# A change to a kernel

A Trainium2 kernel in Tile for eight cores. Each change is traced through the code before it is run; then its result is given, and at the end why.

## The inputs

From the reference program:

~~~python
kernel_name = 'mk_macaron_d1_jaxref_r4_499d14'
~~~

The reference program's inputs, by name, type and shape, before any split over the cores:

~~~text
L0_attn_x: bfloat16 [16, 512, 256]
L0_attn_norm_w: bfloat16 [256]
L0_attn_norm_b: bfloat16 [256]
L0_attn_Win: bfloat16 [256, 1024]
L0_attn_conv_w: bfloat16 [512, 1, 4]
L0_attn_conv_b: bfloat16 [512]
L0_attn_dt_w: bfloat16 [512, 512]
L0_attn_dt_b: bfloat16 [512]
L0_attn_A_log: bfloat16 [512, 64]
L0_attn_D: bfloat16 [512]
L0_attn_Bp: bfloat16 [512, 64]
L0_attn_Cp: bfloat16 [512, 64]
L0_attn_Wout: bfloat16 [512, 256]
L0_ffn_kernel: bfloat16 [256, 256]
L0_ffn_bias: bfloat16 [256]
L0_ffn_a: bfloat16 [256, 16]
L0_ffn_b: bfloat16 [16, 256]
~~~

## The kernel

This version passes the check below. Parts that the changes do not touch are left out, as marked.

~~~python
from contextlib import ExitStack
from concourse import bass, mybir
BF = mybir.dt.bfloat16
F32 = mybir.dt.float32
I32 = mybir.dt.int32
ALU = mybir.AluOpType
AF = mybir.ActivationFunctionType
ET = mybir.EngineType
AX = mybir.AxisListType
P = 128
NB = 2
T = 512
NT = NB * T
DM = 256
DI = 512
NS = 64
# ... lines 17 to 24 stand in the diff
MAGIC = 12582912.0
HALF = (slice(0, 64), slice(64, 128))
def input_shard_spec():
    return {"L0_attn_x": (("core_a", "core_b", "hbm"), None, None)}
def kernel(tc, ins, outs):
    nc = tc.nc
    V, S, G, PE = nc.vector, nc.scalar, nc.gpsimd, nc.tensor
    x = ins["L0_attn_x"]
    w = {k[len("L0_attn_"):] if k.startswith("L0_attn_") else k[len("L0_"):]: v for k, v in ins.items()}
    out = outs[0]
    with ExitStack() as top:
        cp = top.enter_context(tc.sbuf_pool(name="const", bufs=1))
# ... lines 37 to 43 stand in the diff
        weff = cp.tile([P, 2, DM], BF, name="weff")
        hbias = cp.tile([1, DM], BF, name="hbias")
        wout = cp.tile([P, 4, DM], BF, name="wout")
        x1 = cp.tile([P, NJ, DM], F32, name="x1")
        szT = cp.tile([P, 4, NT], BF, name="szT")
        xsDT = cp.tile([P, 4, NT], BF, name="xsDT")
        uts = [cp.tile([P, DI], BF, name=f"u{j}") for j in range(NJ)]
        bct = cp.tile([P, NJ, 2 * NS], BF, name="bct")
# ... lines 52 to 58 stand in the diff
                            pattern=[[step, n]], channel_multiplier=cm)
        ep = top.enter_context(tc.sbuf_pool(name="decay", bufs=2))
        dp = top.enter_context(tc.sbuf_pool(name="dd", bufs=2))
        bp = top.enter_context(tc.sbuf_pool(name="bwin", bufs=3))
        cbp = top.enter_context(tc.sbuf_pool(name="cbd", bufs=2))
        bwin, dds, es, ys, cbds = {}, {}, {}, {}, {}
        def prep_half(hb, eng):
            j, hh = divmod(hb, 2)
            bw = bp.tile([P, 32, 64], BF, name="bw")
            eng.tensor_tensor(bw[:], id64[:, hh * 32:hh * 32 + 32].unsqueeze(2).to_broadcast([P, 32, 64]),
                              bct[:, j, 0:NS].unsqueeze(1).to_broadcast([P, 32, 64]), ALU.mult)
            bwin[hb] = bw
        def prep_cw(hb, eng):
            hh = hb % 2
            flat = cw[hh][:].rearrange("p a b -> p (a b)")
            dst = bass.AP(flat.tensor, flat.offset + 32 * hh, [list(flat.ap[0]), [65, 32]])
            eng.tensor_copy(dst, ct[:, hb * 32:hb * 32 + 32])
        def prep_cb(j, eng):
# ... lines 77 to 100 stand in the diff
                psM = pre.enter_context(tc.psum_pool(name="psM", bufs=4))
                xa = [pp.tile([P, 4, DM], BF, name=f"xa{jh}") for jh in range(2)]
                def load_x(jh):
                    for b in range(NB):
                        nc.sync.dma_start(out=xa[jh][HALF[b]],
                                          in_=x[b, jh * 256:(jh + 1) * 256].rearrange("(j t) m -> t j m", t=64))
                kw = pp.tile([P, 2, DM], BF, name="kw")
                S.dma_start(out=kw[:], in_=w["ffn_kernel"][:, :].rearrange("(k p) f -> p k f", p=P))
                load_x(0)
                la = pp.tile([P, 2, 16], BF, name="la")
                S.dma_start(out=la[:], in_=w["ffn_a"][:, :].rearrange("(k p) f -> p k f", p=P))
                lb = pp.tile([16, DM], BF, name="lb")
                S.dma_start(out=lb[:], in_=w["ffn_b"][:, :])
                bias_raw = pp.tile([1, DM], BF, name="bias_raw")
                S.dma_start(out=bias_raw[:], in_=w["ffn_bias"][:].unsqueeze(0))
                win = pp.tile([P, 2, 2 * DI], BF, name="win")
                winr = w["Win"][:, :].rearrange("(k p) f -> p k f", p=P)
                nc.sync.dma_start(out=win[:, :, 0:DI], in_=winr[:, :, 0:DI])
                load_x(1)
                al = pp.tile([P, 8, NS], BF, name="al")
                for h in range(2):
                    S.dma_start(out=al[HALF[h]], in_=w["A_log"][:, :].rearrange("(k p) f -> p k f", p=64))
                vr = pp.tile([16, P], BF, name="vr")
                for i, nm in enumerate(("conv_b", "dt_b", "D")):
                    nc.sync.dma_start(out=vr[4 * i:4 * i + 4, :], in_=w[nm][:].rearrange("(k p) -> k p", p=P))
                nc.sync.dma_start(out=vr[12:14, :], in_=w["norm_w"][:].rearrange("(k p) -> k p", p=P))
                nc.sync.dma_start(out=vr[14:16, :], in_=w["norm_b"][:].rearrange("(k p) -> k p", p=P))
                cvr = pp.tile([4, P * 4], BF, name="cvr")
                nc.sync.dma_start(out=cvr[:], in_=w["conv_w"][:, 0, :].rearrange("(k p) f -> k (p f)", p=P))
                dtw = pp.tile([P, 4, DI], BF, name="dtw")
                nc.sync.dma_start(out=dtw[:], in_=w["dt_w"][:, :].rearrange("(k p) f -> p k f", p=P))
                bcw = pp.tile([P, 4, 2 * NS], BF, name="bcw")
                nc.sync.dma_start(out=bcw[:, :, 0:NS], in_=w["Bp"][:, :].rearrange("(k p) f -> p k f", p=P))
# ... lines 134 to 193 stand in the diff
                def ln1_apply(jh):
                    pt = psT.tile([P, 1024], BF, name="pt")
                    for jj in range(4):
                        j = jh * 4 + jj
                        V.tensor_scalar(xn[jh][:, jj, :], xa[jh][:, jj, :], mv[:, j, 0:1], rs[:, j:j + 1], ALU.subtract, ALU.mult)
                        for k in range(2):
                            PE.transpose(pt[:, (k * 4 + jj) * P:(k * 4 + jj + 1) * P], xn[jh][:, jj, k * P:(k + 1) * P], ident[:])
                    S.activation(xnT[jh][:], pt[:].rearrange("p (k j c) -> p k j c", k=2, j=4), AF.Copy)
# ... lines 202 to 255 stand in the diff
                        V.tensor_scalar(xn[jh][:, jj, :], x1[:, j, :], mv2[:, j, 0:1], rs2[:, j:j + 1], ALU.subtract, ALU.mult)
                        for k in range(2):
# ... lines 258 to 288 stand in the diff
                        for k in range(2):
                            PE.matmul(pm[:], lhsT=win[:, k, d * P:(d + 1) * P], rhs=hT[jh][:, k, :], start=(k == 0), stop=(k == 1))
                        dst = xp[jh][:, d, :, 3:259].rearrange("p b (j t) -> p j b t", t=64)
                        if d % 2 == 0:
                            V.tensor_copy(dst, split_b(pm[:]))
                        else:
                            S.activation(dst, split_b(pm[:]), AF.Copy)
                    if jh == 0:
                        G.tensor_copy(xp[1][:, :, :, 0:3], xp[0][:, :, :, 256:259])
                def conv(jh):
                    for d in range(4):
                        pm = psM.tile([P, 512], F32, name="pm")
                        for k in range(4):
                            PE.matmul(pm[:], lhsT=dg[:, d, k, :],
                                      rhs=xp[jh][:, d, :, k:k + 256].rearrange("p b (j t) -> p j b t", t=64),
                                      start=(k == 0), stop=(k == 3))
                        S.activation(xsT[:, d, tok(jh)], pm[:], AF.Silu, bias=vv[:, d:d + 1])
                def dtproj(jh):
                    for d in range(4):
                        pm = psM.tile([P, 512], F32, name="pm")
# ... lines 309 to 327 stand in the diff
                        j = jh * 4 + jj
                        for k in range(4):
                            PE.matmul(pm[:, jj * P:(jj + 1) * P], lhsT=xsT[:, k, j * P:(j + 1) * P], rhs=bcw[:, k, :],
                                      start=(k == 0), stop=(k == 3))
                    V.tensor_copy(bct[:, jh * 4:jh * 4 + 4, :], pm[:].rearrange("p (j f) -> p j f", j=4))
                    pm = psM.tile([P, 512], F32, name="pm")
                    for b in range(NB):
                        for k in range(4):
# ... lines 336 to 377 stand in the diff
                yp = scan.enter_context(tc.psum_pool(name="y", bufs=2))
                def outer(t, p):
                    h = hp.tile([P, 512], F32, name="h")
                    n = PIECES[p]
                    for s in range(2):
                        PE.matmul(h[HALF[s], :n], lhsT=bwin[t // 32][HALF[s], t % 32, :],
                                  rhs=uts[t // 64][HALF[s], OFFS[p]:OFFS[p + 1]],
                                  start=True, stop=(t == 0), skip_group_check=True)
                    return h
                def ymm(t, g):
                    j = t // 64
                    if t % 64 == 0:
                        ys[j] = yp.tile([P, DI], F32, name="y")
                        for s in range(2):
                            PE.matmul(ys[j][HALF[1 - s], :], lhsT=cbds[j][HALF[s], :], rhs=uts[j][HALF[s], :],
                                      start=True, stop=False, skip_group_check=True)
                    if g is not None:
                        for s in range(2):
                            PE.matmul(ys[j][HALF[1 - s], :], lhsT=cw[(t // 32) % 2][HALF[s], t % 32, :], rhs=g[HALF[s], :],
                                      start=False, stop=(t % 64 == 63), skip_group_check=True)
                    if t % 64 == 63:
                        S.activation(uts[j][:], ys[j][:], AF.Copy)
# ... lines 400 to 408 stand in the diff
                        g = gp.tile([P, DI], BF, name="g")
                        for p in range(3):
                            n = PIECES[p]
                            V.tensor_tensor(g[:, OFFS[p]:OFFS[p + 1]], hs[p][:, :n], es[k][:, r, OFFS[p]:OFFS[p + 1]], ALU.mult)
                            if t < T - 1:
                                h = nxt
                                for s in range(2):
                                    PE.matmul(h[HALF[s], :n], lhsT=id64[HALF[s], :], rhs=g[HALF[s], OFFS[p]:OFFS[p + 1]],
                                              start=False, stop=True, skip_group_check=True)
                                hs[p] = h
                                tn, pn = (t, p + 1) if p < 2 else (t + 1, 0)
                                if tn < T - 1:
# ... lines 421 to 433 stand in the diff
                        if t >= T - TB + 2 and t < T - TB + 10:
                            d = t - (T - TB + 2)
                            S.activation(szT[:, d // 2, (d % 2) * 512:(d % 2 + 1) * 512], szT[:, d // 2, (d % 2) * 512:(d % 2 + 1) * 512], AF.Silu)
                        gprev = g
                    ymm(T - 1, gprev)
        with ExitStack() as post:
            qp = post.enter_context(tc.sbuf_pool(name="post", bufs=4))
            qs = post.enter_context(tc.sbuf_pool(name="posts", bufs=1))
            psA = post.enter_context(tc.psum_pool(name="psA", bufs=2))
            psB = post.enter_context(tc.psum_pool(name="psB", bufs=2))
            psC = post.enter_context(tc.psum_pool(name="psC", bufs=2))
            psD = post.enter_context(tc.psum_pool(name="psD", bufs=2))
            SEND = ((0, 1), (2, 3), (4, 5), (6,), (7,))
            mine = [qs.tile([P, len(js), DM], BF, name=f"mine{i}") for i, js in enumerate(SEND)]
            every = [qs.tile([P, 8, len(js) * DM], BF, name=f"every{i}") for i, js in enumerate(SEND)]
            yas, obs, x2s, x2ns, mvs = {}, {}, {}, {}, {}
            def s_gate(j):
                ya = psA.tile([P, 4, P], F32, name="ya")
                for d in range(4):
                    PE.matmul(ya[:, d, :], lhsT=uts[j][:, d * P:(d + 1) * P], rhs=perm[:], start=True, stop=False)
                    PE.matmul(ya[:, d, :], lhsT=ident[:], rhs=xsDT[:, d, j * P:(j + 1) * P], start=False, stop=True)
                yg = qp.tile([P, 4, P], BF, name="yg")
                V.tensor_tensor(yg[:], ya[:], szT[:, :, j * P:(j + 1) * P], ALU.mult)
                ob = psB.tile([P, DM], F32, name="ob")
                for d in range(4):
                    PE.matmul(ob[:], lhsT=yg[:, d, :], rhs=wout[:, d, :], start=(d == 0), stop=(d == 3))
                obs[j] = ob
            def s_norm(j):
                x2 = qp.tile([P, DM], F32, name="x2")
                V.tensor_add(x2[:], obs[j][:], x1[:, j, :])
                st3 = qp.tile([P, 6], F32, name="st3")
                mv3 = qp.tile([P, 2], F32, name="mv3")
                rs3 = qp.tile([P, 1], F32, name="rs3")
                V.bn_stats(st3[:], x2[:])
                V.bn_aggr(mv3[:], st3[:])
                V.tensor_scalar(rs3[:], mv3[:, 1:2], EPS, None, ALU.add)
                G.tensor_tensor(rs3[:], rs3[:], negh[:, 0:1], ALU.pow)
                x2s[j] = x2
                mvs[j] = (mv3, rs3)
# ... lines 473 to 479 stand in the diff
                x2T = qp.tile([P, 2, P], BF, name="x2T")
                S.activation(x2T[:], pt[:], AF.Copy)
                pf = psD.tile([P, DM], F32, name="pf")
                PE.matmul(pf[:], lhsT=ones[:], rhs=hbias[:], start=True, stop=False)
                for k in range(2):
                    PE.matmul(pf[:], lhsT=x2T[:, k, :], rhs=weff[:, k, :], start=False, stop=(k == 1))
                yas[j] = pf
            def s_out(j):
                i = next(i for i, js in enumerate(SEND) if j in js)
                V.tensor_add(mine[i][:, j - SEND[i][0], :], yas[j][:], x2s[j][:])
                return i if j == SEND[i][-1] else None
            with tc.collective(replica_groups=[list(range(8))], shared_outs=[e[:] for e in every], sems=len(SEND)) as cc:
                sent = []
                def send(i):
                    cc.remote_dma_broadcast_einops(every[i][:], mine[i][:].rearrange("p j f -> p (j f)"), remote_sem=cc.sems[i],
                                                   repeat="R p f -> S p R f")
                def receive(i):
                    cc.wait_inc(cc.sems[i], 16, acquire=[every[i][:]])
                    for jj, j in enumerate(SEND[i]):
                        for b in range(NB):
                            eng = nc.sync if b == 0 else S
                            eng.dma_start(out=out[b::2, j * 64:(j + 1) * 64, :].rearrange("r t m -> t r m"),
                                          in_=every[i][HALF[b], :, jj * DM:(jj + 1) * DM])
                for step in range(NJ + 3):
                    if 3 <= step:
                        i = s_out(step - 3)
                        if i is not None:
                            send(i)
                    if 2 <= step < NJ + 2:
                        s_ffn(step - 2)
                    if 1 <= step < NJ + 1:
                        s_norm(step - 1)
                    if step < NJ:
# ... lines 513 to 515 left out
~~~

## The check

Each version is built for the chip and then run in the instruction-level simulator with its race detector on. The run must end, and the outputs must be finite and agree with the reference within bounds. A version can fail by a data race, a semaphore race, a deadlock, NaN or inf, wrong values, a read of memory that it has not written, or a refusal by the build. The simulator fills memory that was never written with NaN and refuses most reads of bytes that still belong to an earlier tile. Tile gives a tile its slot at its first write; tiles of one tag take their slots in the order in which the code first writes them, while other ready work may be reordered; a deadlock over slots is found when the kernel is built.

## Change 1, to the kernel above

~~~diff
--- before.py
+++ after.py
@@ -17,8 +17,11 @@
 NJ = 8
 TB = 32
 NBLK = T // TB
-SL = 512 // TB
-NQ = 64 // SL
+BLOCKS = [(0, 8), (8, 8), (16, 16)] + [(t0, TB) for t0 in range(TB, T, TB)]
+LENS = (8, 16, 32)
+NQ = {n: n // 8 for n in LENS}
+UNITS = [(bi, i) for bi, (_, n) in enumerate(BLOCKS) for i in range(n)]
+LEAD = 16
 PIECES = (171, 171, 170)
 OFFS = (0, 171, 342, 512)
 EPS = 1e-5
@@ -37,7 +40,7 @@
         ident = cp.tile([P, P], BF, name="ident")
         id64 = cp.tile([P, 64], BF, name="id64")
         perm = cp.tile([P, P], BF, name="perm")
-        mask16 = cp.tile([P, SL], BF, name="mask16")
+        mask16 = cp.tile([P, 512 // TB], BF, name="mask16")
         negh = cp.tile([P, NJ], F32, name="negh")
         V.memset(negh[:], -0.5)
         ones = cp.tile([1, P], BF, name="ones")
@@ -52,7 +55,8 @@
         cb = cp.tile([P, NJ], F32, name="cb")
         ct = cp.tile([P, T], BF, name="ct")
         dtS = cp.tile([P, 8, T], BF, name="dtS")
-        aw = cp.tile([P, 8, NQ, NS], BF, name="aw")
+        aw = {n: cp.tile([P, 8, NQ[n], NS], BF, name=f"aw{n}") for n in (16, TB)}
+        masks = {}
         cw = [cp.tile([P, 32, 64], BF, name=f"cw{h}") for h in range(2)]
         def diag_from(dst, n, base, cm, step):
             G.affine_select(out=dst, in_=dst, compare_op=ALU.not_equal, fill=1.0, base=base,
@@ -77,24 +81,31 @@
             c = cbp.tile([P, 64], BF, name="cbd")
             eng.tensor_scalar(c[:], id64[:], cb[:, j:j + 1], None, ALU.mult)
             cbds[j] = c
-        def prep_dd(k, engs):
-            dd = dp.tile([P, 8, SL, TB], BF, name="dd")
+        def prep_dd(bi, engs):
+            t0, n = BLOCKS[bi]
+            c = 512 // n
+            dd = dp.tile([P, 8, 512], BF, name="dd")
             for e in range(8):
-                engs[e].tensor_tensor(dd[:, e], mask16[:].unsqueeze(2).to_broadcast([P, SL, TB]),
-                                      dtS[:, e, k * TB:(k + 1) * TB].unsqueeze(1).to_broadcast([P, SL, TB]), ALU.mult)
-            dds[k] = dd
+                m = masks[n][:].rearrange("p (c t) -> p c t", t=n) if n in masks else mask16[:].unsqueeze(2).to_broadcast([P, c, n])
+                engs[e].tensor_tensor(dd[:, e].rearrange("p (c t) -> p c t", t=n), m,
+                                      dtS[:, e, t0:t0 + n].unsqueeze(1).to_broadcast([P, c, n]), ALU.mult)
+            dds[bi] = dd
         with ExitStack() as work:
             ap = work.enter_context(tc.psum_pool(name="a", bufs=2))
-            def decay_unit(k, i):
-                if i == 0:
+            def decay_unit(bi, i):
+                t0, n = BLOCKS[bi]
+                c = 512 // n
+                k = t0 // TB
+                if t0 % TB == 0 and i == 0:
                     es[k] = ep.tile([P, TB, DI], BF, name="E")
-                e, q = divmod(i, NQ)
-                a = ap.tile([P, SL, TB], F32, name="a")
+                e, q = divmod(i, NQ[n])
+                a = ap.tile([P, 512], F32, name="a")
                 for s in range(2):
-                    PE.matmul(a[HALF[s]], lhsT=aw[HALF[1 - s], e, q, :], rhs=dds[k][HALF[1 - s], e],
+                    PE.matmul(a[HALF[s]], lhsT=aw[n][HALF[1 - s], e, q, :], rhs=dds[bi][HALF[1 - s], e],
                               start=True, stop=True, skip_group_check=True)
-                d0 = e * 64 + q * SL
-                S.activation(es[k][:, :, d0:d0 + SL].rearrange("p t d -> p d t"), a[:], AF.Exp)
+                d0 = e * 64 + q * c
+                S.activation(es[k][:, t0 % TB:t0 % TB + n, d0:d0 + c].rearrange("p t d -> p d t"),
+                             a[:].rearrange("p (d t) -> p d t", t=n), AF.Exp)
             with ExitStack() as pre:
                 pp = pre.enter_context(tc.sbuf_pool(name="pre", bufs=1))
                 psT = pre.enter_context(tc.psum_pool(name="psT", bufs=2))
@@ -134,60 +145,47 @@
                 nc.sync.dma_start(out=bcw[:, :, NS:2 * NS], in_=w["Cp"][:, :].rearrange("(k p) f -> p k f", p=P))
                 nc.sync.dma_start(out=win[:, :, DI:2 * DI], in_=winr[:, :, DI:2 * DI])
                 nc.sync.dma_start(out=wout[:], in_=w["Wout"][:, :].rearrange("(k p) f -> p k f", p=P))
-                G.memset(ident[:], 0.0)
-                diag_from(ident[:], P, 0, 1, -1)
-                G.memset(id64[:], 0.0)
-                diag_from(id64[:], 64, 0, 1, -1)
-                diag_from(id64[:], 64, -64, 1, -1)
-                G.memset(perm[:], 0.0)
-                diag_from(perm[:], P, -64, 1, -1)
-                diag_from(perm[:], P, 64, 1, -1)
-                V.memset(ones[:], 1.0)
-                for h in range(2):
-                    V.memset(cw[h][:], 0.0)
-                V.tensor_add(mask16[:], id64[:, 0:SL], id64[:, SL:2 * SL])
-                for q in range(2, NQ):
-                    V.tensor_add(mask16[:], mask16[:], id64[:, q * SL:(q + 1) * SL])
-                mq = pp.tile([P, NQ], F32, name="mq")
-                V.tensor_reduce(out=mq[:], in_=id64[:].rearrange("p (q r) -> p q r", r=SL), axis=AX.X, op=ALU.add)
-                kf = pp.tile([P, 2 * DM], F32, name="kf")
-                S.activation(kf[:], kw[:].rearrange("p k f -> p (k f)"), AF.Copy)
+                vv = pp.tile([P, 32], F32, name="vv")
                 am = pp.tile([P, 1], F32, name="am")
-                V.tensor_reduce(out=am[:], in_=kw[:].rearrange("p k f -> p (k f)"), axis=AX.X, op=ALU.max,
-                                apply_absolute_value=True)
                 amb = pp.tile([P, 1], BF, name="amb")
-                V.tensor_copy(amb[:], am[:])
-                pt = psT.tile([P, 1024], BF, name="pt")
-                PE.transpose(pt[0:1, 0:P], amb[:], ident[:])
                 g1 = pp.tile([1, 1], F32, name="g1")
-                V.reduce_max(out=g1[:], in_=pt[0:1, 0:P], axis=AX.X)
                 g1b = pp.tile([1, 1], BF, name="g1b")
-                V.tensor_copy(g1b[:], g1[:])
-                pm = psM.tile([P, 512], F32, name="pm")
-                PE.matmul(pm[:, 0:1], lhsT=ones[:], rhs=g1b[:], start=True, stop=True)
                 laT = pp.tile([16, 2, P], BF, name="laT")
-                pt = psT.tile([P, 1024], BF, name="pt")
-                for k in range(2):
-                    PE.transpose(pt[0:16, k * P:(k + 1) * P], la[:, k, :], ident[:])
-                S.activation(laT[:], pt[0:16, 0:2 * P].rearrange("p (k f) -> p k f", k=2), AF.Copy)
-                pl = psM.tile([P, 512], F32, name="pm")
-                for k in range(2):
-                    PE.matmul(pl[:, k * DM:(k + 1) * DM], lhsT=laT[:, k, :], rhs=lb[:], start=True, stop=True)
                 sc = pp.tile([P, 8], F32, name="sc")
                 mx, s0, shi, slo, inv, nh, nl, rr = (sc[:, i:i + 1] for i in range(8))
+                qc = pp.tile([P, 2 * DM], F32, name="qc")
+                qd = pp.tile([P, 2 * DM], F32, name="qd")
+                mq = {n: pp.tile([P, NQ[n]], F32, name=f"mq{n}") for n in (16, 32)}
+                aw[8] = pp.tile([P, 8, 1, NS], BF, name="aw8")
+                masks[8] = pp.tile([P, 512], BF, name="m8")
+                masks[16] = pp.tile([P, 512], BF, name="m16")
+                warm = pp.tile([P, 1], F32, name="warm")
                 st = pp.tile([P, NJ, 6], F32, name="st")
                 mv = pp.tile([P, NJ, 2], F32, name="mv")
                 rs = pp.tile([P, NJ], F32, name="rs")
                 xn = [pp.tile([P, 4, DM], BF, name=f"xn{jh}") for jh in range(2)]
                 xnT = [pp.tile([P, 2, 4, P], BF, name=f"xnT{jh}") for jh in range(2)]
+                hT = [t[:].rearrange("p k j c -> p k (j c)") for t in xnT]
                 st2 = pp.tile([P, NJ, 6], F32, name="st2")
                 mv2 = pp.tile([P, NJ, 2], F32, name="mv2")
                 rs2 = pp.tile([P, NJ], F32, name="rs2")
-                hT = [t[:].rearrange("p k j c -> p k (j c)") for t in xnT]
-                def ln1_stats(jh):
-                    for j in range(jh * 4, jh * 4 + 4):
-                        V.bn_stats(st[:, j, :], xa[jh][:, j % 4, :])
+                dg = pp.tile([P, 4, 4, P], BF, name="dg")
+                xp = [pp.tile([P, 4, NB, 259], BF, name=f"xp{jh}") for jh in range(2)]
+                xsT = xsDT
+                dtT = [pp.tile([P, 4, 512], BF, name=f"dtT{jh}") for jh in range(2)]
+                af = dtT[1][:].rearrange("p d t -> p (d t)")[:, 0:1024].bitcast(F32).rearrange("p (k s) -> p k s", k=8)
+                bcp = qc[:].rearrange("p (j s) -> p j s", j=NJ)
+                kwf = kw[:].rearrange("p k f -> p (k f)")
+                def tok(jh):
+                    return slice(jh * 512, (jh + 1) * 512)
+                def split_b(ap):
+                    return ap.rearrange("p (j b t) -> p j b t", b=NB, t=64)
+                def ln1_stats(jh, jjs):
+                    for jj in jjs:
+                        j = jh * 4 + jj
+                        V.bn_stats(st[:, j, :], xa[jh][:, jj, :])
                         V.bn_aggr(mv[:, j, :], st[:, j, :])
+                def ln1_rs(jh):
                     r = slice(jh * 4, jh * 4 + 4)
                     V.tensor_scalar(rs[:, r], mv[:, r, 1], EPS, None, ALU.add)
                     G.tensor_tensor(rs[:, r], rs[:, r], negh[:, r], ALU.pow)
@@ -202,54 +200,27 @@
                 def split(hi, lo, src):
                     V.tensor_single_scalar(hi.bitcast(I32), src.bitcast(I32), -4096, ALU.bitwise_and)
                     V.tensor_sub(lo, src, hi)
-                V.tensor_copy(mx, pm[:, 0:1])
-                V.tensor_scalar(s0, mx, 1.0 / 7.0, None, ALU.mult)
-                split(shi, slo, s0)
-                V.scalar_tensor_tensor(rr, shi, -7.0, mx, ALU.mult, ALU.add)
-                V.scalar_tensor_tensor(rr, slo, -7.0, rr, ALU.mult, ALU.add)
-                V.scalar_tensor_tensor(s0, rr, 1.0 / 7.0, s0, ALU.mult, ALU.add)
-                V.reciprocal(inv, s0)
-                split(shi, slo, s0)
-                V.tensor_scalar(nh, shi, -1.0, None, ALU.mult)
-                V.tensor_scalar(nl, slo, -1.0, None, ALU.mult)
-                qc = pp.tile([P, 2 * DM], F32, name="qc")
-                qd = pp.tile([P, 2 * DM], F32, name="qd")
-                ln1_stats(0)
-                V.tensor_scalar(qc[:], kf[:], inv, -0.5, ALU.mult, ALU.add)
-                V.tensor_scalar(qc[:], qc[:], MAGIC, MAGIC, ALU.add, ALU.subtract)
-                V.tensor_scalar(qc[:], qc[:], 0.5, None, ALU.add)
-                ln1_apply(0)
-                V.scalar_tensor_tensor(qd[:], qc[:], nh, kf[:], ALU.mult, ALU.add)
-                V.scalar_tensor_tensor(qd[:], qc[:], nl, qd[:], ALU.mult, ALU.add)
-                V.scalar_tensor_tensor(qd[:], qd[:], inv, qc[:], ALU.mult, ALU.add)
-                V.tensor_scalar(qd[:], qd[:], MAGIC, MAGIC, ALU.add, ALU.subtract)
-                V.tensor_scalar(qd[:], qd[:], -8.0, 7.0, ALU.max, ALU.min)
-                V.scalar_tensor_tensor(qd[:], qd[:], s0, pl[:], ALU.mult, ALU.add)
-                V.tensor_scalar(weff[:].rearrange("p k f -> p (k f)"), qd[:], 0.5, None, ALU.mult)
-                V.tensor_scalar(hbias[:], bias_raw[:], 0.5, None, ALU.mult)
-                def ffn1(jh):
-                    pms = []
-                    for jp in range(2):
-                        pm = psM.tile([P, 512], F32, name="pm")
-                        pms.append(pm)
-                        for i in range(2):
-                            jj = jp * 2 + i
-                            o = pm[:, i * DM:(i + 1) * DM]
-                            PE.matmul(o, lhsT=ident[:], rhs=xa[jh][:, jj, :], start=True, stop=False)
-                            PE.matmul(o, lhsT=ones[:], rhs=hbias[:], start=False, stop=False)
-                            for k in range(2):
-                                PE.matmul(o, lhsT=xnT[jh][:, k, jj, :], rhs=weff[:, k, :], start=False, stop=(k == 1))
-                        j = jh * 4 + jp * 2
-                        S.activation(x1[:, j:j + 2, :], pm[:].rearrange("p (j f) -> p j f", j=2), AF.Copy)
-                    return pms
-                def ln2(jh, pms):
-                    for jj in range(4):
-                        j = jh * 4 + jj
+                def ffn1(jh, jp):
+                    pm = psM.tile([P, 512], F32, name="pm")
+                    for i in range(2):
+                        jj = jp * 2 + i
+                        o = pm[:, i * DM:(i + 1) * DM]
+                        PE.matmul(o, lhsT=ident[:], rhs=xa[jh][:, jj, :], start=True, stop=False)
+                        PE.matmul(o, lhsT=ones[:], rhs=hbias[:], start=False, stop=False)
+                        for k in range(2):
+                            PE.matmul(o, lhsT=xnT[jh][:, k, jj, :], rhs=weff[:, k, :], start=False, stop=(k == 1))
+                    j = jh * 4 + jp * 2
+                    S.activation(x1[:, j:j + 2, :], pm[:].rearrange("p (j f) -> p j f", j=2), AF.Copy)
+                def ln2_stats(jh, jp):
+                    j0 = jh * 4 + jp * 2
+                    for j in range(j0, j0 + 2):
                         V.bn_stats(st2[:, j, :], x1[:, j, :])
+                    for j in range(j0, j0 + 2):
                         V.bn_aggr(mv2[:, j, :], st2[:, j, :])
-                    r = slice(jh * 4, jh * 4 + 4)
+                    r = slice(j0, j0 + 2)
                     V.tensor_scalar(rs2[:, r], mv2[:, r, 1], 1.0 + EPS, EPS * EPS, ALU.mult, ALU.add)
                     G.tensor_tensor(rs2[:, r], rs2[:, r], negh[:, r], ALU.pow)
+                def ln2_apply(jh):
                     pt = psT.tile([P, 1024], BF, name="pt")
                     for jj in range(4):
                         j = jh * 4 + jj
@@ -258,31 +229,6 @@
                             PE.transpose(pt[:, (k * 4 + jj) * P:(k * 4 + jj + 1) * P], xn[jh][:, jj, k * P:(k + 1) * P], ident[:])
                     S.activation(hT[jh][:, 0, :], pt[:, 0:512], AF.Identity, scale=vv[:, 12:13], bias=vv[:, 14:15])
                     V.tensor_scalar(hT[jh][:, 1, :], pt[:, 512:1024], vv[:, 13:14], vv[:, 15:16], ALU.mult, ALU.add)
-                pms0 = ffn1(0)
-                pt = psT.tile([P, 1024], BF, name="pt")
-                PE.transpose(pt[:, 0:16], vr[:], ident[0:16, 0:16])
-                for f in range(4):
-                    PE.transpose(pt[:, 16 + 4 * f:20 + 4 * f], cvr[:].rearrange("k (p f) -> k p f", f=4)[:, :, f], ident[0:4, 0:4])
-                vv = pp.tile([P, 32], F32, name="vv")
-                V.tensor_copy(vv[:], pt[:, 0:32])
-                ln1_stats(1)
-                ln1_apply(1)
-                ln2(0, pms0)
-                pms1 = ffn1(1)
-                dg = pp.tile([P, 4, 4, P], BF, name="dg")
-                for d in range(4):
-                    for k in range(4):
-                        V.tensor_scalar(dg[:, d, k, :], ident[:], vv[:, 16 + 4 * k + d:17 + 4 * k + d], None, ALU.mult)
-                af = kf[:].rearrange("p (k s) -> p k s", k=8)
-                S.activation(af, al[:], AF.Exp)
-                xp = [pp.tile([P, 4, NB, 259], BF, name=f"xp{jh}") for jh in range(2)]
-                V.memset(xp[0][:, :, :, 0:3], 0.0)
-                xsT = xsDT
-                dtT = [pp.tile([P, 4, 512], BF, name=f"dtT{jh}") for jh in range(2)]
-                def tok(jh):
-                    return slice(jh * 512, (jh + 1) * 512)
-                def split_b(ap):
-                    return ap.rearrange("p (j b t) -> p j b t", b=NB, t=64)
                 def inproj(jh):
                     for d in range(4):
                         pm = psM.tile([P, 512], F32, name="pm")
@@ -309,19 +255,22 @@
                         for k in range(4):
                             PE.matmul(pm[:], lhsT=dtw[:, k, d * P:(d + 1) * P], rhs=xsT[:, k, tok(jh)], start=(k == 0), stop=(k == 3))
                         S.activation(dtT[jh][:, d, :], pm[:], AF.Softplus, bias=vv[:, 4 + d:5 + d])
-                def dt_by_state(jh):
+                def dt_by_state(jh, eng):
                     for b in range(NB):
                         for g in range(2):
-                            V.tensor_copy(dtS[HALF[1 - b], g::2, jh * 256:(jh + 1) * 256].rearrange("p d (j t) -> p d j t", t=64),
-                                          dtT[jh][HALF[g], :, :].rearrange("p d (j b t) -> p d j b t", b=NB, t=64)[:, :, :, b, :])
-                def make_u(jh):
+                            eng.tensor_copy(dtS[HALF[1 - b], g::2, jh * 256:(jh + 1) * 256].rearrange("p d (j t) -> p d j t", t=64),
+                                            dtT[jh][HALF[g], :, :].rearrange("p d (j b t) -> p d j b t", b=NB, t=64)[:, :, :, b, :])
+                def make_u(jh, jj, eng):
+                    c = slice(jj * P, (jj + 1) * P)
+                    eng.tensor_tensor(dtT[jh][:, :, c], dtT[jh][:, :, c], xsT[:, :, jh * 512 + jj * P:jh * 512 + (jj + 1) * P], ALU.mult)
+                def u_by_token(jh, jj, on_act):
+                    pt = psT.tile([P, 1024], BF, name="pt")
                     for d in range(4):
-                        V.tensor_mul(dtT[jh][:, d, :], dtT[jh][:, d, :], xsT[:, d, tok(jh)])
-                    for j in range(jh * 4, jh * 4 + 4):
-                        pt = psT.tile([P, 1024], BF, name="pt")
-                        for d in range(4):
-                            PE.transpose(pt[:, d * P:(d + 1) * P], dtT[jh][:, d, (j % 4) * P:(j % 4 + 1) * P], ident[:])
-                        V.tensor_copy(uts[j][:], pt[:, 0:DI])
+                        PE.transpose(pt[:, d * P:(d + 1) * P], dtT[jh][:, d, jj * P:(jj + 1) * P], ident[:])
+                    if on_act:
+                        S.activation(uts[jh * 4 + jj][:], pt[:, 0:DI], AF.Copy)
+                    else:
+                        V.tensor_copy(uts[jh * 4 + jj][:], pt[:, 0:DI])
                 def make_bc(jh):
                     pm = psM.tile([P, 512], F32, name="pm")
                     for jj in range(4):
@@ -336,42 +285,143 @@
                             PE.matmul(pm[HALF[b], 0:256], lhsT=bcw[:, k, NS:2 * NS], rhs=split_b(xsT[:, k, tok(jh)])[:, :, b, :],
                                       start=(k == 0), stop=(k == 3))
                     V.tensor_copy(ct[:, jh * 256:(jh + 1) * 256], pm[:, 0:256])
-                inproj(0)
-                ln2(1, pms1)
-                conv(0)
-                inproj(1)
-                conv(1)
-                for q in range(NQ):
-                    V.tensor_scalar(aw[:, :, q, :], af, mq[:, q:q + 1], -1.0, ALU.mult, ALU.mult)
-                dtproj(0)
-                dt_by_state(0)
-                prep_dd(0, [V, V, V, V, V, V, G, G])
-                dtproj(1)
-                for i in range(8):
-                    decay_unit(0, i)
-                make_bc(0)
-                make_u(0)
-                prep_half(0, V)
-                prep_cw(0, G)
-                for i in range(8, 20):
-                    decay_unit(0, i)
-                make_bc(1)
-                bcp = qc[:].rearrange("p (j s) -> p j s", j=NJ)
-                V.tensor_mul(bcp, bct[:, :, 0:NS], bct[:, :, NS:2 * NS])
-                V.tensor_reduce(out=cb[:], in_=bcp, axis=AX.X, op=ALU.add)
-                prep_cb(0, V)
-                dt_by_state(1)
-                make_u(1)
-                for jh in range(2):
+                def make_cb(jh):
+                    js = slice(jh * 4, jh * 4 + 4)
+                    V.tensor_mul(bcp[:, js], bct[:, js, 0:NS], bct[:, js, NS:2 * NS])
+                    V.tensor_reduce(out=cb[:, js], in_=bcp[:, js], axis=AX.X, op=ALU.add)
+                def zproj(jh, d):
+                    pm = psM.tile([P, 512], F32, name="pm")
+                    for k in range(2):
+                        PE.matmul(pm[:], lhsT=win[:, k, DI + d * P:DI + (d + 1) * P], rhs=hT[jh][:, k, :], start=(k == 0), stop=(k == 1))
+                    if d % 2:
+                        V.tensor_copy(szT[:, d, tok(jh)], pm[:])
+                    else:
+                        S.activation(szT[:, d, tok(jh)], pm[:], AF.Copy)
+                with tc.manual_schedule(engines={ET.PE, ET.DVE, ET.Activation, ET.Pool}):
+                    V.memset(ones[:], 1.0)
+                    V.memset(xp[0][:, :, :, 0:3], 0.0)
+                    V.memset(warm[:], 0.0)
+                    G.memset(ident[:], 0.0)
+                    diag_from(ident[:], P, 0, 1, -1)
+                    G.memset(id64[:], 0.0)
+                    diag_from(id64[:], 64, 0, 1, -1)
+                    diag_from(id64[:], 64, -64, 1, -1)
+                    V.tensor_reduce(out=am[:], in_=kwf, axis=AX.X, op=ALU.max, apply_absolute_value=True)
+                    V.tensor_copy(amb[:], am[:])
+                    pt = psT.tile([P, 1024], BF, name="pt")
+                    PE.transpose(pt[0:1, 0:P], amb[:], ident[:])
+                    ln1_stats(0, (0, 1))
+                    V.reduce_max(out=g1[:], in_=pt[0:1, 0:P], axis=AX.X)
+                    V.tensor_copy(g1b[:], g1[:])
+                    pm = psM.tile([P, 512], F32, name="pm")
+                    PE.matmul(pm[:, 0:1], lhsT=ones[:], rhs=g1b[:], start=True, stop=True)
+                    ln1_stats(0, (2, 3))
+                    ln1_rs(0)
+                    pt = psT.tile([P, 1024], BF, name="pt")
+                    for k in range(2):
+                        PE.transpose(pt[0:16, k * P:(k + 1) * P], la[:, k, :], ident[:])
+                    S.activation(laT[:], pt[0:16, 0:2 * P].rearrange("p (k f) -> p k f", k=2), AF.Copy, scale=0.5)
+                    pl = psM.tile([P, 512], F32, name="pm")
+                    for k in range(2):
+                        PE.matmul(pl[:, k * DM:(k + 1) * DM], lhsT=laT[:, k, :], rhs=lb[:], start=True, stop=True)
+                    V.tensor_copy(mx, pm[:, 0:1])
+                    V.tensor_scalar(s0, mx, 1.0 / 7.0, None, ALU.mult)
+                    split(shi, slo, s0)
+                    V.scalar_tensor_tensor(rr, shi, -7.0, mx, ALU.mult, ALU.add)
+                    V.scalar_tensor_tensor(rr, slo, -7.0, rr, ALU.mult, ALU.add)
+                    V.scalar_tensor_tensor(s0, rr, 1.0 / 7.0, s0, ALU.mult, ALU.add)
+                    V.reciprocal(inv, s0)
+                    V.tensor_scalar(qc[:], kwf, inv, -0.5, ALU.mult, ALU.add)
+                    ln1_apply(0)
+                    split(shi, slo, s0)
+                    V.tensor_scalar(nh, shi, -1.0, None, ALU.mult)
+                    V.tensor_scalar(nl, slo, -1.0, None, ALU.mult)
+                    V.tensor_scalar(rr, s0, 0.5, None, ALU.mult)
+                    V.tensor_scalar(qc[:], qc[:], MAGIC, MAGIC, ALU.add, ALU.subtract)
+                    V.tensor_scalar(qc[:], qc[:], 0.5, None, ALU.add)
+                    V.scalar_tensor_tensor(qd[:], qc[:], nh, kwf, ALU.mult, ALU.add)
+                    V.scalar_tensor_tensor(qd[:], qc[:], nl, qd[:], ALU.mult, ALU.add)
+                    V.scalar_tensor_tensor(qd[:], qd[:], inv, qc[:], ALU.mult, ALU.add)
+                    V.tensor_scalar(qd[:], qd[:], MAGIC, MAGIC, ALU.add, ALU.subtract)
+                    V.tensor_scalar(qd[:], qd[:], -8.0, 7.0, ALU.max, ALU.min)
+                    V.scalar_tensor_tensor(weff[:].rearrange("p k f -> p (k f)"), qd[:], rr, pl[:], ALU.mult, ALU.add)
+                    pt = psT.tile([P, 1024], BF, name="pt")
+                    PE.transpose(pt[:, 0:16], vr[:], ident[0:16, 0:16])
+                    for f in range(4):
+                        PE.transpose(pt[:, 16 + 4 * f:20 + 4 * f], cvr[:].rearrange("k (p f) -> k p f", f=4)[:, :, f], ident[0:4, 0:4])
+                    S.activation(hbias[:], bias_raw[:], AF.Copy, scale=0.5)
+                    S.activation(vv[:], pt[:, 0:32], AF.Copy)
+                    S.activation(af, al[:], AF.Exp)
+                    S.activation(warm[:], warm[:], AF.Silu)
                     for d in range(4):
-                        pm = psM.tile([P, 512], F32, name="pm")
-                        for k in range(2):
-                            PE.matmul(pm[:], lhsT=win[:, k, DI + d * P:DI + (d + 1) * P], rhs=hT[jh][:, k, :], start=(k == 0), stop=(k == 1))
-                        V.tensor_copy(szT[:, d, tok(jh)], pm[:])
-                for d in range(4):
-                    V.tensor_scalar(xsT[:, d, :], xsT[:, d, :], vv[:, 8 + d:9 + d], None, ALU.mult)
-                for i in range(20, 8 * NQ):
-                    decay_unit(0, i)
+                        for k in range(4):
+                            S.activation(dg[:, d, k, :], ident[:], AF.Copy, scale=vv[:, 16 + 4 * k + d:17 + 4 * k + d])
+                    G.memset(perm[:], 0.0)
+                    diag_from(perm[:], P, -64, 1, -1)
+                    diag_from(perm[:], P, 64, 1, -1)
+                    ffn1(0, 0)
+                    ffn1(0, 1)
+                    ln1_stats(1, (0, 1, 2, 3))
+                    ln1_rs(1)
+                    ln2_stats(0, 0)
+                    ln2_stats(0, 1)
+                    ln1_apply(1)
+                    ln2_apply(0)
+                    ffn1(1, 0)
+                    ffn1(1, 1)
+                    for h in range(2):
+                        G.memset(cw[h][:], 0.0)
+                    inproj(0)
+                    ln2_stats(1, 0)
+                    ln2_stats(1, 1)
+                    ln2_apply(1)
+                    conv(0)
+                    inproj(1)
+                    conv(1)
+                    V.tensor_add(mask16[:], id64[:, 0:16], id64[:, 16:32])
+                    for q in range(2, 4):
+                        V.tensor_add(mask16[:], mask16[:], id64[:, q * 16:(q + 1) * 16])
+                    for n in (16, 32):
+                        V.tensor_reduce(out=mq[n][:], in_=id64[:].rearrange("p (q r) -> p q r", r=512 // n), axis=AX.X, op=ALU.add)
+                        for q in range(NQ[n]):
+                            V.tensor_scalar(aw[n][:, :, q, :], af, mq[n][:, q:q + 1], -1.0, ALU.mult, ALU.mult)
+                    V.tensor_scalar(aw[8][:, :, 0, :], af, -1.0, None, ALU.mult)
+                    G.tensor_copy(masks[8][:].rearrange("p (c t) -> p c t", t=8), id64[:].unsqueeze(2).to_broadcast([P, 64, 8]))
+                    G.tensor_tensor(masks[16][:].rearrange("p (c t) -> p c t", t=16), id64[:, 0:32].unsqueeze(2).to_broadcast([P, 32, 16]),
+                                    id64[:, 32:64].unsqueeze(2).to_broadcast([P, 32, 16]), ALU.add)
+                    dtproj(0)
+                    dt_by_state(0, V)
+                    prep_dd(0, [V] * 8)
+                    dtproj(1)
+                    for bi, i in UNITS[:8]:
+                        decay_unit(bi, i)
+                    make_bc(0)
+                    make_u(0, 0, V)
+                    prep_half(0, G)
+                    prep_cw(0, V)
+                    prep_dd(1, [V] * 8)
+                    u_by_token(0, 0, False)
+                    make_cb(0)
+                    prep_cb(0, V)
+                    for bi, i in UNITS[8:LEAD]:
+                        decay_unit(bi, i)
+                    prep_dd(2, [V] * 8)
+                    dt_by_state(1, G)
+                    for jj in range(1, 4):
+                        make_u(0, jj, G)
+                    for jj in range(1, 4):
+                        u_by_token(0, jj, jj == 2)
+                    make_bc(1)
+                    make_cb(1)
+                    for jj in range(4):
+                        make_u(1, jj, V)
+                    for jj in range(4):
+                        u_by_token(1, jj, jj % 2)
+                    for jh in range(2):
+                        for d in range(4):
+                            zproj(jh, d)
+                    for d in range(4):
+                        V.tensor_scalar(xsT[:, d, :], xsT[:, d, :], vv[:, 8 + d:9 + d], None, ALU.mult)
             with ExitStack() as scan:
                 gp = scan.enter_context(tc.sbuf_pool(name="g", bufs=4))
                 hp = scan.enter_context(tc.psum_pool(name="h", bufs=4))
@@ -400,9 +450,9 @@
                 with tc.manual_schedule(engines={ET.PE, ET.DVE, ET.Activation, ET.Pool}):
                     hs = [outer(0, p) for p in range(3)]
                     nxt = outer(1, 0)
-                    prep_dd(1, [G] * 8)
-                    decay_unit(1, 0)
+                    prep_dd(3, [G] * 8)
                     prep_half(1, G)
+                    made = LEAD
                     gprev = None
                     for t in range(1, T):
                         k, r = divmod(t, TB)
@@ -421,13 +471,16 @@
                                     nxt = outer(tn, pn)
                             if p == 0:
                                 ymm(t - 1, gprev)
-                            if p == 1 and k + 1 < NBLK:
-                                decay_unit(k + 1, r)
+                            if p == 1:
+                                goal = min(2 * TB, LEAD + (3 * t + 1) // 2) if t < TB else min(len(UNITS), TB + t + 1)
+                                while made < goal:
+                                    decay_unit(*UNITS[made])
+                                    made += 1
                         if r == 2 and k + 1 < NBLK:
                             prep_cw(k + 1, G)
                         if r == 2:
                             if k + 2 < NBLK:
-                                prep_dd(k + 2, [G] * 8)
+                                prep_dd(k + 4, [G] * 8)
                                 prep_half(k + 2, G)
                                 if k % 2 == 0:
                                     prep_cb((k + 2) // 2, G)
@@ -473,7 +526,9 @@
             def s_ffn(j):
                 mv3, rs3 = mvs[j]
                 x2n = qp.tile([P, DM], BF, name="x2n")
-                V.tensor_scalar(x2n[:], x2s[j][:], mv3[:, 0:1], rs3[:], ALU.subtract, ALU.mult)
+                nm3 = qp.tile([P, 1], F32, name="nm3")
+                V.scalar_tensor_tensor(nm3[:], mv3[:, 0:1], -1.0, rs3[:], ALU.mult, ALU.mult)
+                S.activation(x2n[:], x2s[j][:], AF.Identity, bias=nm3[:], scale=rs3[:])
                 pt = psC.tile([P, 2, P], BF, name="ptc")
                 for k in range(2):
                     PE.transpose(pt[:, k, :], x2n[:, k * P:(k + 1) * P], ident[:])
~~~

### Trace

1. The hunks, in order.
- Constants: `SL` goes. New are `BLOCKS` (18 blocks), `NQ` = {8:1, 16:2, 32:4}, `UNITS` and `LEAD = 16`.
- Const pool: `mask16` keeps 16 columns; `aw` becomes two tiles (16, 32); `masks` is a dict.
- `prep_dd`/`decay_unit`: indexed by block, with variable `n` and `c = 512 // n`; tags `dd` (2 slots), `E` (2), `a` (2 PSUM banks).
- Prologue: `kf` goes; `aw8`, `m8`, `m16`, `warm` are added; `af` becomes a view of `dtT[1]`; tiles are declared early.
- Quantisation, ffn1, ln2 and later stages are split and placed in a `manual_schedule`; some work moves to G or S.
- Scan: `prep_dd(3)`, a `made`/`goal` counter, `prep_dd(k + 4)`.
- Post: `s_ffn` normalises on ScalarE with the new tile `nm3`.

2. Block arithmetic. 8+8+16+15·32 = 512 units. For n=8, `e=i`, c=64, d0=64e. For n=16, i=31 does not occur; i=15 gives e=7, q=1, d0=448+32=480, columns 480:512. For n=32, i=31 gives e=7, q=3, d0=496. Each block fills all 512 columns of its rows. The 512-wide fp32 `a` is exactly one bank, and `(d t)` in `a` matches `(c t)` in `dd`.

3. Masks. n=8 uses `id64` (64 columns repeated 8 times). n=16 adds `id64[:, 0:32]` and `id64[:, 32:64]`, so column p%32; `mq[16]` sums groups of 32, giving 2 columns. n=32 uses `mask16` and 4 groups of 16. Product `aw·dd` therefore picks one channel `d` per column in each case. Values agree with the old scheme.

4. Does anything use `aw[8]`, `m8` or `m16` after `pre` closes? Blocks 0 and 1 are units 0–15, all emitted by `UNITS[:8]` and `UNITS[8:LEAD]`. `prep_dd(2)` uses `m16` inside `pre`. From block 3 on, `n in masks` is false and `mask16` serves. Closed.

5. `af` over `dtT[1]`: 1024 bf16 are 512 fp32, 8×64. It is written by `S.activation(af, al[:], AF.Exp)` and read by the three `aw` builds, all before `dtproj(0)` and `dtproj(1)`. The overwrite is a tracked WAR on one tile. Closed. `bcp` over `qc` likewise comes after the last quantisation read.

6. Quantisation. `rr` serves the refinement of `s0`, then becomes `0.5*s0`; `laT` carries 0.5, so `weff = qd*rr + pl` equals half the former sum. `kwf` in bf16 has the same values as the removed fp32 copy. `hbias` is halved on S before `ffn1`. Closed.

7. First reads in the new order. `vv` is filled from `pt[:, 0:32]`, whose 16 + 4·4 columns are all transposed before. `dg`, `ln2_apply` and `conv` follow `vv`. `xp[0]` pads are memset first; `xp[1]` pads come from `xp[0]` in `inproj(0)`. `cw` is zeroed before `prep_cw(0, V)`. `make_cb(0)` fills `cb[:, 0:4]` before `prep_cb(0, V)`. `dt_by_state(0, V)` fills dtS 0:256 before blocks 0–2. `hT[jh]` overwrites `xnT[jh]` only after `ffn1(jh, ·)`. All written before read.

8. Operands. G gets `dt_by_state(1, G)`, `make_u`, masks: all SBUF, none PSUM. `dt_by_state(1, G)` moves data between partition halves; the Trainium skill does not state a refusal of that for a Pool copy, so a small doubt remains. S reads PSUM for `vv`, `uts`, `szT`. `AF.Copy` with a per-partition `scale` fits `func(scale*in+bias)`, which the Trainium skill, on ScalarE, allows with pointer operands.

9. Prologue slots. PSUM: a 2, psT 2, psM 4 = 8 banks. `pm` with the maximum is read into `mx` after `pl` is written; two of four slots. The fourth `pt` needs the second one freed by the `laT` activation, earlier on S. Every reuse there waits only on earlier code. No cycle.

10. SBUF bytes, since two tiles grew. Const: 960 small, 1024+512+2048, then 4·8192, bct 2048, cb 32, ct 1024, dtS 8192, aw 6144, cw 8192 = 62944. E 65536, dd 16384, bw 12288, cbd 256. Sum 157408.
`pre`: loads 17728; vv, am, amb, g1, g1b, laT, sc 800; qc, qd 4096; mq 64; aw8 and masks 3072; warm 32; statistics 576; xn, xnT 8192; dg 4096; xp 8320; dtT 8192 = 55168.
Total 212576 against 208 KiB = 212992 (the usable size in the Trainium skill's SBUF page, given there as approximate). It fits, with little to spare.

11. `made` against need. t=1: goal 18. t=2: 19. t=10: 31. t=11: 33, so block 2 is complete well before row 16 is read. t=31: goal 16+47 = 63. Is unit 63 missing at t=32? At t=32, p=0 reads columns 0:171 and p=1 reads 171:342; then goal 65 makes units 63 and 64; p=2 reads 342:512. Unit 63 writes 496:512, before p=2 in program order. Closed by `if p == 1`.

12. E slots. Unit 32 opens es[1] at t=11. Unit 64 opens es[2] at t=32, p=1; es[0] was last read at t=31. Middle trip t=100: goal 133; last, 512 units by t=479. Closed.

13. `dd` slots. 0→A, 1→B, 2→A after units 0–7, 3→B after units 8–15. At t=2, `prep_dd(4)` wants A while dds[2] is read by units 16–31, the last emitted at t=11. So a Pool write precedes in code the readers of the tile it replaces. Is it a cycle? Pool waits; PE's units 19–31 need dds[2] (done in the prologue), and units 32 on need `prep_dd(3)`, which is ahead of the stalled write on Pool. `prep_half(1, G)` and `prep_cw(1, G)` are also ahead. Behind it stand only `prep_half(2)` and `prep_cb(1)`, used at about t=63 or 64. Block 4 is first used at t=32. PE, S and V do not need stalled Pool work before t=11, so the slot frees and Pool resumes. This holds if the build keeps order per engine, as `engines={...}` suggests.

14. Later `dd`: at t=34 `prep_dd(5)` takes B, whose dds[3] ended at unit 63 (t=32). At k=13, `prep_dd(17)` is the last block; the guard `k + 2 < NBLK` stops it. Closed.

15. Post: `nm3 = -mean*rs`, then Identity with `scale=rs3` and `bias=nm3` equals `(x-mean)*rs`. The tag has 4 slots; both reads follow soon. No collective semaphore changes.

16. Weighing. No value, unwritten-read or race fault is found. The riskiest new access is the early `prep_dd(4)` write into the slot of dds[2]; it is closed by the fact that nothing behind it on Pool is needed before t=11. Lesser doubts are the small margin and the cross-half Pool copy. The forecast is a pass.

Verdict before the run: it passes the check (chance of passing: 72 in 100).

### Result

The version passed the check.

## Why change 1 passed

A near version deadlocked:

~~~text
concourse.bass_interp.DeadlockException: Deadlock detected!
Tile dd_938 (needed by I-939, InstTensorTensor from kernel.py::90) is waiting for a slot of tag 'dd' (without tag= or offset=, a tile's tag is its name) of pool 'dd' (bufs=2); all of that tag's slots are held by dd_716, dd_871.
If the tiles on a line above must be live at the same time, raise bufs= for their tag or give some of them another tag.
Core 0, ins I-847, BassTilePoolBoundary (release boundary of pool pre) from kernel.py::109 deadlocked waiting for instruction I-1075, InstMatmult from kernel.py::104 to complete in instruction I-847
[cut]
~~~

From that version to this one:

~~~diff
--- before.py
+++ after.py
@@ -56,5 +56,5 @@
         ct = cp.tile([P, T], BF, name="ct")
         dtS = cp.tile([P, 8, T], BF, name="dtS")
-        aw = {TB: cp.tile([P, 8, NQ[TB], NS], BF, name="aw")}
+        aw = {n: cp.tile([P, 8, NQ[n], NS], BF, name=f"aw{n}") for n in (16, TB)}
         masks = {}
         cw = [cp.tile([P, 32, 64], BF, name=f"cw{h}") for h in range(2)]
@@ -158,5 +158,4 @@
                 mq = {n: pp.tile([P, NQ[n]], F32, name=f"mq{n}") for n in (16, 32)}
                 aw[8] = pp.tile([P, 8, 1, NS], BF, name="aw8")
-                aw[16] = pp.tile([P, 8, 2, NS], BF, name="aw16")
                 masks[8] = pp.tile([P, 512], BF, name="m8")
                 masks[16] = pp.tile([P, 512], BF, name="m16")
~~~

The version passes because `aw[16]` lives as long as its readers. Block 2 has `n = 16`. Its units 16 to 31 come after `LEAD = 16`, so they are emitted in the scan, from t=1 to t=11, and read `aw[n]` there. `aw = {n: cp.tile(...) for n in (16, TB)}` keeps that tile in the constant pool. `aw[8]`, `m8` and `m16` may sit in `pp`: their last users, `UNITS[:LEAD]` and `prep_dd(2)`, come before `pre` closes.

The near version had `aw[16] = pp.tile(...)`. The release boundary of `pre`, I-847, then had to wait for I-1075, a matmul of `decay_unit`, likely one of units 16 to 31, which read `aw[16]`. The scan's work likely needs what that boundary releases, and I-1075 lies behind that work on PE.

The `dd` line is the same jam seen from Pool. dd_938, likely block 4 at t=2, wants a slot while dd_716 and dd_871, likely blocks 2 and 3, hold both. dd_716, the first to be freed, waits for those same units; dd_871 waits for units 32 to 63, which come behind them. In the passing version the request waits too, but units 16 to 31 run and free the slot.

The rule, which the message shows for one reader: a pool's release waits for every reader of its tiles. That the scan's tiles need the released space is likely; the cut message does not print it.

On a chip. No chip run of this version is shown, and a pass in the simulator leaves that open.

The trace in hindsight. The forecast was right. Step 13 decided it: it follows the `dd` slot request of `prep_dd(4)` and shows Pool resuming after unit 31. Its account lists only "need dds[2]" for units 19 to 31; they also read `aw[16]`. Step 4 asks the right question about tiles used after `pre` closes, but covers `aw[8]`, `m8` and `m16`, not `aw[16]`. Step 1 notes the two const tiles without their lifetime. So the near version's risk is only partly closed.

No step's conclusion is false, but two asides are loose. Step 10 says that two tiles grew, while in the diff no tile grows: tiles such as `aw16`, `aw8`, `m8`, `m16` and `warm` are added and `kf` goes. Step 15 speaks of both reads, while the printed code reads `nm3` once, as the bias of the activation. The recount gives 62944 + 65536 + 16384 + 12288 + 256 + 55168 = 212576.

The result settles the space margin, and for the checker the cross-half Pool copy of step 8. Step 13 rests on a guess that `manual_schedule` keeps order per engine.

To carry over. When work is split so that part of it moves past the close of a pool, list every tile the moved part reads, weights as well as data, and check that each one's pool outlives the last read. A slot-wait message can be only the downstream sign of a pool release that waits for such a reader.
